# A change to a kernel

A Trainium2 kernel in raw Bass. Each change is traced through the code before it is run; then its result is given, and at the end why.

## The inputs

From the reference program:

~~~python
kernel_name = 'mk_vit_tower_cls_d1_tok_img512_r4_04ffef'
~~~

The reference program's inputs, by name, type and shape:

~~~text
x: float32 [64, 2, 104, 104]
cls_tok: float32 [1, 1, 128]
L0_tok_gamma: float32 [10, 104, 104]
L0_tok_beta: float32 [10, 104, 104]
L0_tok_W: float32 [128, 10, 8, 8]
L0_tok_b: float32 [128]
L0_attn_x_mark_enc: float32 [32, 128, 4]
L0_attn_x_dec: float32 [32, 64, 128]
L0_attn_x_mark_dec: float32 [32, 64, 4]
L0_attn_edge_index: int32 [2, 1024]
L0_attn_W1: float32 [1, 4]
L0_attn_b1: float32 [4]
L0_attn_W2: float32 [4, 4]
L0_attn_b2: float32 [4]
L0_attn_Wp: float32 [128, 640]
L0_attn_bp: float32 [128]
L0_ffn_ln_g: float32 [128]
L0_ffn_ln_b: float32 [128]
L0_ffn_Wq: float32 [128, 128]
L0_ffn_Wk: float32 [128, 128]
L0_ffn_Wv: float32 [128, 128]
L0_ffn_Wo: float32 [128, 128]
L0_ffn_qn_g: float32 [64]
L0_ffn_kn_g: float32 [64]
L0_ffn_gate_W: float32 [128, 8]
L0_ffn_gate_b: float32 [8]
L0_ffn_W1: float32 [8, 128, 512]
L0_ffn_b1: float32 [8, 512]
L0_ffn_W2: float32 [8, 512, 128]
L0_ffn_b2: float32 [8, 128]
~~~

## The kernel

This version passes the check below. Parts that the changes do not touch are left out, as marked.

~~~python
from contextlib import ExitStack
import concourse.bass as bass
from concourse import mybir
F32 = mybir.dt.float32
F16 = mybir.dt.float16
I32 = mybir.dt.int32
ALU = mybir.AluOpType
ACT = mybir.ActivationFunctionType
AX = mybir.AxisListType
B, C, S = 64, 2, 104
HP, PATCH = 4, 8
NP = S // PATCH
FRAME = S + 2 * HP
NG1 = FRAME // PATCH
SHIFTS = 5
D = 128
TOK = NP * NP + 1
NB = 4
G = B // NB
T = NB * TOK
TH = T // 2
QC = TOK // 2
TILES = T // QC
H, DH = 2, 64
E, FF = 8, 512
CH = FF // D
SLOTS = E * CH
GATE_PARTS = ((0, 1), (1, 4), (4, E))
LAG = 3
NHID, NPART = 3, 4
# ... lines 31 to 47 left out
           "roots2": 33, "cast": 34, "hx": 36, "hx_lo": 36}
QK_0 = {"q": 38, "sums_q": 40, "k": 40, "sums_k": 42, "root0": 44, "root1": 44, "root2": 44, "wide": 45,
        "cast": 46, "kn": 48}
FIRST_1 = {"fix0": 46, "fix1": 47, "fix2": 48, "fix3": 49, "mean": 50, "dev": 52, "sq": 53, "var": 54, "root0": 56,
# ... lines 52 to 65 stand in the diff
KP = C * PATCH * PATCH
R1, R0 = 4, 3
COL_B1, COL_TB, COL_BP, COL_LNG, COL_LNB, COL_CLS, COL_QN, COL_KN = 0, 32, 33, 34, 35, 36, 37, 38
PACK_A = {"gamma": SHIFTS * NP * NP, "conv_w": SHIFTS * D}
PACK_B = {"beta": SHIFTS * NP * NP, "cols": 39, "scal": 28, "wp": 5 * D, "wv": D, "wo": D,
          "wqk": 2 * D, "gate_w": E, "gate_b": E, "b2": E}
def vit_tower(nc, first1, first0, cells1, cells0, pack_a, pack_b, edge, w1, w2, out):
    with ExitStack() as ctx:
        def sb(name, shape, dt=F32):
            return ctx.enter_context(nc.sbuf_tensor(name, shape, dt))
        def sem(name):
            return ctx.enter_context(nc.semaphore(name))
        bank = [ctx.enter_context(nc.psum_tensor(f"pair{i}", [128, 2, 512], F32)) for i in range(4)]
        hid_ps = bank[0:2]
        eo_ps = bank[2]
        fr_ps = bank[3]
# ... lines 82 to 91 left out
        for name, layout in (("pack_a", PACK_A), ("pack_b", PACK_B)):
            whole = sb(name + "_sb", [128, sum(layout.values())])
# ... lines 94 to 98 left out
        gam, conv_w, beta, cols, scal = (packs[n] for n in ("gamma", "conv_w", "beta", "cols", "scal"))
        wp_t, wv_s, wo_s, wqk_s = (packs[n] for n in ("wp", "wv", "wo", "wqk"))
# ... lines 101 to 114 left out
        adj_h, adj_l, plain_h, plain_l = (sb(n, [128, D], F16) for n in ("adj_h", "adj_l", "plain_h", "plain_l"))
        gcn_m = sb("gcn_m", [128, 4 * D])
        gcn_c = sb("gcn_c", [128, 1])
        wqk_h, wqk_l = (sb(n, [128, 2 * D], F16) for n in ("wqk_h", "wqk_l"))
        wv_h, wv_l = (sb(n, [128, D], F16) for n in ("wv_h", "wv_l"))
# ... lines 120 to 142 left out
        def take(n, whole=area):
# ... lines 144 to 179 left out
        N1, N0 = NG1 * BZ, NP * BZ
        sum_x, sum_sq, rim_x, rim_sq = (take(N1) for _ in range(4))
        sq1 = [take(N1) for _ in range(2)]
        row1 = [take(N1) for _ in range(R1)]
        row0 = [take(N0) for _ in range(R0)]
        xg = [take(N0) for _ in range(XG)]
        assert at[0] <= AREA, at[0]
# ... lines 187 to 193 stand in the diff
        all1_in, all0_in, mul_a, shift_a, conv_a, tok_a, sums_a, edge_step, rim_step = map(
            sem, ("all1_in", "all0_in", "mul_a", "shift_a", "conv_a", "tok_a", "sums_a", "edge_step", "rim_step"))
        part_step, part_ps, img_step = ([sem(f"{n}{k}") for k in "az"] for n in ("part_step", "part_ps", "img_step"))
        shift_done = sem("shift_done")
        pe_prep, act_prep, dve_prep, pool_prep = map(sem, ("pe_prep", "act_prep", "dve_prep", "pool_prep"))
        stat_step, mul_done = map(sem, ("stat_step", "mul_done"))
        conv_done, tok_done = map(sem, ("conv_done", "tok_done"))
        mean_ps, dev_ready, sq_ready, var_ps = map(sem, ("mean_ps", "dev_ready", "sq_ready", "var_ps"))
        var_out, root_ready, root_step, root_cast = (
            {kind: sem(f"{n}_{kind}") for kind in ROOTS}
            for n in ("var_out", "root_ready", "root_step", "root_cast"))
        tokh_ready, tokl_ready, xn_ready, xnh_ready, xnl_ready = map(
            sem, ("tokh_ready", "tokl_ready", "xn_ready", "xnh_ready", "xnl_ready"))
        g_ps, h1_ready, gcn_ps, h2_ready = map(sem, ("g_ps", "h1_ready", "gcn_ps", "h2_ready"))
        mean2_ps, dev2_ready, sq2_ready, var2_ps = map(sem, ("mean2_ps", "dev2_ready", "sq2_ready", "var2_ps"))
        hx_ready, hxh_ready, hxl_ready, split_step = map(sem, ("hx_ready", "hxh_ready", "hxl_ready", "split_step"))
# ... lines 210 to 218 left out
        gate_in = [sem(f"gate_in{n}") for n in range(len(GATE_PARTS))]
        hid_ps_ready, hid_ready, hhi_act, hhi_dve = map(sem, ("hid_ps_ready", "hid_ready", "hhi_act", "hhi_dve"))
        hlo_ready, chunk_used, tmp_ready = map(sem, ("hlo_ready", "chunk_used", "tmp_ready"))
        half_used, half_ready, base_done, out_done = map(sem, ("half_used", "half_ready", "base_done", "out_done"))
        PREP_PE, PREP_ACT, PREP_DVE = 8, 7, 22
# ... lines 224 to 230 left out
        def score_ps_at(b):
            return hid_ps[b // 2][0:QC, :, (b % 2) * 3 * QC:(b % 2 + 1) * 3 * QC]
        def hi_on_act(slot):
            return slot % CH > 0
        def his(g, slot):
            return g * (SLOTS - E) + len([n for n in range(slot) if hi_on_act(n)])
        def steps_in(slots, slot):
# ... lines 238 to 245 stand in the diff
        @block.sync
        def _(sp):
# ... lines 248 to 254 stand in the diff
                if p >= R0:
                    sp.wait_ge(mul_done, SHIFTS * (p - R0 + 1))
                sp.dma_start(row0[p % R0], cells0[p]).then_inc(row0_in[p % R0], 16)
            def weights(e):
                if e >= 2:
                    sp.wait_ge(wlo_done, 2 * (e - 1))
                for k, w in enumerate((w1, w2)):
                    sp.dma_start(staged[e][k], w[:, e * FF:(e + 1) * FF]).then_inc(w_in[e], 16)
            sp.dma_start(all0, first0).then_inc(all0_in, 16)
            sp.dma_start(all1, first1).then_inc(all1_in, 16)
            sp.dma_start(packs["pack_b"][:, :], pack_b).then_inc(pack_b_in, 16)
# ... lines 266 to 271 stand in the diff
                if p == W_ROW:
                    sp.wait_ge(pe_prep, PREP_PE)
                    sp.wait_ge(dve_prep, PREP_DVE)
                    weights(0)
# ... lines 276 to 278 left out
            def gates(g, later=True):
                sp.wait_ge(gt_ready, g + 1)
                sp.dma_start(gate_dram, gt_t[:, :]).then_inc(gate_out, 16)
                sp.wait_ge(gate_out, 16 * (g + 1))
                if later:
                    sp.wait_ge(tmp_ready, g * E)
                for n, (e0, e1) in enumerate(GATE_PARTS):
                    sp.dma_start(gbc[:, e0 * T:e1 * T], gate_dram[e0 * TILES:e1 * TILES, :].rearrange("r q -> (r q)")
                                 .partition_broadcast(128)).then_inc(gate_in[n], 16)
# ... lines 288 to 301 left out
        def _(pool):
# ... lines 303 to 309 left out
            for n, v in enumerate((EPS_TOK, EPS_LN, EPS_LN * EPS_LN, EPS_L2)):
# ... lines 311 to 317 left out
            pool.affine_select(out=mask[:, :], in_=mask[:, :], compare_op=ALU.is_ge, fill=MASKED,
                               base=0, pattern=[[-1, QC]], channel_multiplier=1).then_inc(pool_prep, 1)
            pool.memset(mean_16[:, :], 1.0 / D).then_inc(pool_prep, 1)
            pool.wait_ge(pool_prep, 15)
# ... lines 322 to 336 stand in the diff
            def split(e):
                pool.wait_ge(w_in[e], 32)
                for k, (hi, lo) in enumerate(((w1h, w1l), (w2h, w2l))):
                    w, src = slice(e * FF, (e + 1) * FF), staged[e][k]
# ... lines 341 to 349 stand in the diff
                    pool.wait_ge(tmp_ready, g * E + e + 1)
                    if e == 0:
                        pool.wait_ge(base_done, 16 * (g + 1))
                    if e or later:
                        pool.wait_ge(out_done, 16 * (g * E + e))
                    if g == 0 and e + 4 < E:
                        split(e + 4)
                    pool.dma_start(out[:, g * T:(g + 1) * T], tmp[e % 2], accum_op=ALU.add).then_inc(out_done, 16)
                    if e == 1 and ahead:
                        tokens_lo(g + 2)
            for g in range(G):
                weigh(g, later=g > 0, ahead=g < G - 2)
        @block.scalar
        def _(act):
            act.dma_start(edge_i[:, :], edge).then_inc(edge_in, 16)
            act.dma_start(packs["pack_a"][:, :], pack_a).then_inc(pack_a_in, 16)
            def prep_evac(p):
# ... lines 367 to 374 left out
                if p == 4:
                    act.wait_ge(pe_prep, 4)
                    nc.scalar.activation(adj, hid_ps[0][:, 0, 0:128], ACT.Copy).then_inc(act_prep, 1)
                if p == 5:
                    act.wait_ge(pe_prep, 6)
                    nc.scalar.activation(gcn_c[:, :], hid_ps[0][:, 0, 128:129], ACT.Identity,
                                         bias=col(COL_BP)).then_inc(act_prep, 1)
                if p == 6:
                    act.wait_ge(pe_prep, 8)
                    nc.scalar.activation(att_b[:, 0:3], hid_ps[0][:, 0, 256:259], ACT.Copy).then_inc(act_prep, 1)
                    act.wait_ge(dve_prep, PREP_DVE)
                    nc.scalar.activation(att_b[:, 3:4], hid_ps[0][:, 0, 256:257], ACT.Identity,
                                         scale=gq[:, 1:2]).then_inc(act_prep, 1)
            def squares(a):
                act.wait_ge(row1_in[a % R1], 16 * (a // R1 + 1))
                if a == 0:
                    nc.scalar.activation(sum_sq, row1[0], ACT.Square).then_inc(xsq_done, 1)
# ... lines 392 to 398 stand in the diff
                for n, func in enumerate((ACT.Copy, ACT.Square)):
                    for b in range(BA):
                        if n:
                            act.wait_ge(sums_a, b + 1)
                        nc.scalar.activation(junk[b], all1.rearrange("p (c b) -> p b c", b=BA)[:, b, :], func,
                                             accum_out=stats[0][:, n * BA + b:n * BA + b + 1]).then_inc(sums_a, 1)
            def tokens_first(c):
                r0, r1 = CHUNKS[c]
                act.wait_ge(conv_a, c + 1)
                dst = ht[:, 0:BA * TOK].rearrange("p (b t) -> p t b", t=TOK)[:, 1 + r0 * NP:1 + r1 * NP, :]
                nc.scalar.activation(dst, chunk_ps(c).rearrange("p (j b) -> p j b", b=BA), ACT.Copy).then_inc(tok_a, 1)
            def tokens_out(p, j):
# ... lines 411 to 417 stand in the diff
                                     bias=eps[0:QC, at:at + 1], scale=scale).then_inc(var_out[kind], 1)
            def early(g, step):
                if step == "tok_hi":
                    act.wait_ge(fixed, NB * (g + 1))
                    nc.scalar.activation(two(part_h), tokens(g), ACT.Copy).then_inc(tokh_ready, 1)
# ... lines 423 to 427 left out
                if step[:4] == "relu":
                    c = int(step[4])
                    act.wait_ge(g_ps, g + 1)
                    nc.scalar.activation(two(h1[:, c * T:(c + 1) * T]), halves(fr_ps), ACT.Relu,
                                         bias=scal[:, 4 + c:5 + c], scale=scal[:, c:c + 1]).then_inc(h1_ready, 1)
# ... lines 433 to 478 left out
            def attention(g, later, ahead):
                for b in range(NB):
                    values_evac(g, b, later)
                for b in range(NB):
                    exps(g, b)
                nc.scalar.activation(primer[:, :], eps[0:1, 0:1], ACT.Gelu_apprx_tanh)
                o_evac(g, 0)
                y_evac(g, 0)
                o_evac(g, 1)
                y_evac(g, 1)
                if ahead:
                    graph(g + 1, "sq2")
                act.wait_ge(lg_step, 3 * (g + 1))
                nc.scalar.activation(lge[:, :], lg[:, :], ACT.Tanh, scale=0.5).then_inc(lge_ready, 1)
# ... lines 493 to 523 left out
            sums_first()
            act.wait_ge(pack_b_in, 16)
            nc.scalar.activation(ht[:, :].rearrange("p (b t) -> p t b", t=TOK)[:, 0, :],
                                 col(COL_CLS).broadcast_to([128, B]), ACT.Copy).then_inc(tok_a, 1)
# ... lines 528 to 538 stand in the diff
                        tokens_out(p, j)
                if n in ACT_PREP:
# ... lines 541 to 551 stand in the diff
            ffn(G - 2, False)
            attention(G - 1, True, False)
            for slot in range(SLOTS):
                experts(G - 1, slot)
        @block.tensor
        def _(pe):
            mm, tr = nc.tensor.matmul, nc.tensor.transpose
            def prepare(p):
                if p == 1:
# ... lines 561 to 563 left out
                    for n, src in enumerate((gam, beta)):
                        for s in range(SHIFTS):
                            last = mm(hid_ps[0][:, n, 0:NP * NP], conv_w[:, s * D:(s + 1) * D],
                                      src[:, s * NP * NP:(s + 1) * NP * NP], start=(s == 0), stop=(s == SHIFTS - 1))
# ... lines 568 to 579 left out
                if p == 4:
                    pe.wait_ge(act_prep, 4)
                    mm(hid_ps[1][:, 0, :], adj, wp_t[:, D:5 * D], start=True, stop=True).then_inc(pe_prep, 1)
                    for k in range(4):
                        last = mm(hid_ps[0][:, 0, D:D + 1], wp_t[:, (k + 1) * D:(k + 2) * D], scal[:, 24 + k:25 + k],
                                  start=(k == 0), stop=(k == 3))
                    last.then_inc(pe_prep, 1)
                if p == 5:
                    pe.wait_ge(act_prep, 5)
                    mm(hid_ps[0][:, 0, 2 * D:2 * D + 1], wqk_s[:, 0:D], col(COL_LNB), start=True, stop=True)
                    mm(hid_ps[0][:, 0, 2 * D + 1:2 * D + 2], wqk_s[:, D:2 * D], col(COL_LNB), start=True, stop=True).then_inc(pe_prep, 1)
                    mm(hid_ps[0][:, 0, 2 * D + 2:2 * D + 3], wv_s, col(COL_LNB), start=True, stop=True).then_inc(pe_prep, 1)
            def conv_first():
                for shift in range(SHIFTS):
                    pe.wait_ge(mul_a, shift + 1)
                    for c, (r0, r1) in enumerate(CHUNKS):
                        last = mm(chunk_ps(c), conv_w[:, shift * D:(shift + 1) * D],
                                  ag[shift % 2][:, r0 * NP * BA:r1 * NP * BA],
                                  start=(shift == 0), stop=(shift == SHIFTS - 1))
                        if shift == SHIFTS - 1:
                            last.then_inc(conv_a, 1)
                    if shift < SHIFTS - 1:
                        last.then_inc(shift_a, 1)
            def conv(n):
                p, shift = divmod(n, SHIFTS)
                pe.wait_ge(mul_done, n + 1)
# ... lines 606 to 614 stand in the diff
                if shift < SHIFTS - 1:
                    last.then_inc(shift_done, 1)
            def image_stats(part, n, ps):
                pe.wait_ge(part_step[part], 3)
                mm(ps, count_m[:, :], stats[part][:, 0:2 * n], start=True, stop=True).then_inc(part_ps[part], 1)
            def both(lhs, rhs, start=True, stop=True):
                for j in range(2):
                    last = mm(fr_ps[:, j, 0:TH], lhs, rhs[:, j, :], start=start, stop=stop)
                return last
# ... lines 624 to 627 left out
            def means(src):
                for t in range(TILES):
                    last = mm(fr_ps[0:QC, 0, t:t + 1], src[:, t * QC:(t + 1) * QC], mean_m[:, 0:1],
                              start=True, stop=True)
                return last
            def cast_roots(g, kind):
# ... lines 634 to 637 left out
                for t in range(TILES):
# ... lines 639 to 643 left out
                    last = tr(fr_ps[:, t // NB, (t % NB) * QC:(t % NB + 1) * QC], rows, ident[0:QC, 0:QC])
                last.then_inc(root_cast[kind], 1)
            def early(g, step, later=True):
# ... lines 647 to 651 left out
                if step == "mean" and later:
# ... lines 653 to 660 left out
                    cast_roots(g, "ln1")
                if step == "edges":
                    pe.wait_ge(split_step, 2)
                    pe.wait_ge(xnl_ready, g + 1)
# ... lines 665 to 671 stand in the diff
                    last = both(gcn_m[:, step * D:(step + 1) * D], two(h1[:, step * T:(step + 1) * T]),
                                start=False, stop=(step == 3))
                    if step == 3:
                        last.then_inc(gcn_ps, 1)
# ... lines 676 to 683 left out
            def of_hx(c):
                both(wqk_h[:, c:c + D], two(xh_h), stop=False)
                both(wqk_h[:, c:c + D], two(xh_l), start=False, stop=False)
                return both(wqk_l[:, c:c + D], two(xh_h), start=False)
            def queries_keys(g, step):
                def sums(n, src):
                    for t in range(TILES):
                        c = SUMS_AT + 2 * (n * TILES + t)
                        last = mm(fr_ps[0:QC, 0, c:c + 2], src[:, t * QC:(t + 1) * QC],
# ... lines 693 to 697 left out
                if step == "sums_q":
                    pe.wait_ge(ss_ready, 2 * g + 1)
                    pe.wait_ge(q_ready, g + 1)
                    sums(0, sqq)
                if step == "k":
                    of_hx(D).then_inc(k_ps, 1)
                if step == "sums_k":
                    pe.wait_ge(k_ready, g + 1)
                    pe.wait_ge(ss_ready, 2 * (g + 1))
                    sums(1, sqk).then_inc(ss_ps, 1)
                if step == "cast":
                    cast_roots(g, "qk")
            def values(g, b, later):
                if b == 0 and later:
                    pe.wait_ge(hhi_act, his(g, 0) - 1)
                if b == 2 and later:
                    pe.wait_ge(hhi_act, his(g, 0))
                for k in range(2):
                    t = 2 * b + k
                    for n, (x_part, w_part) in enumerate(((xh_h, wv_h), (xh_l, wv_h), (xh_h, wv_l))):
                        last = mm(hid_ps[b // 2][0:QC, b % 2, k * D:(k + 1) * D],
                                  x_part[:, t * QC:(t + 1) * QC], w_part[:, :], start=(n == 0), stop=(n == 2))
                last.then_inc(vp_ps, 1)
            def scores(g, m):
# ... lines 722 to 724 left out
                for b in (2 * m, 2 * m + 1):
                    ps = score_ps_at(b)
                    for c in range(2):
                        w = (c + 1) * QC
                        for h in range(H):
                            p = slice(h * DH, (h + 1) * DH)
                            mm(ps[:, h, c * QC:c * QC + w], qs[p, (2 * b + c) * QC:(2 * b + c + 1) * QC],
                               kb[p, b * TOK:b * TOK + w], start=(b == 2 * m and c == 0), stop=False)
                for h in range(H):
                    corners = hid_ps[m][0:QC, h, 0:2 * 3 * QC].rearrange("p (i j n) -> p i j n", i=2, j=3)[:, :, 0:3:2, :]
                    last = mm(corners, identb[:, :], mask[:, :].unsqueeze(1).unsqueeze(1).broadcast_to([QC, 2, 2, QC]),
                              start=False, stop=True)
                last.then_inc(score_ps, 1)
            def turn_probs(g, b, later):
# ... lines 739 to 743 left out
                for n in range(3 * H):
                    last = tr(eo_ps[0:QC, b % 2, n * QC:(n + 1) * QC],
                              probs[:, b * SCORE + n * QC:b * SCORE + (n + 1) * QC], ident[0:QC, 0:QC])
                last.then_inc(pt_ps, 1)
            def weigh(g, b):
                pe.wait_ge(pt_ready, g * NB + b + 1)
                for k in range(2):
                    for h in range(H):
# ... lines 752 to 754 left out
                        last = mm(hid_ps[0][h * DH:(h + 1) * DH, b // 2, y0 + k * QC:y0 + TOK], vp[:, v0:v0 + DH],
# ... lines 756 to 764 left out
            def attention(g, later, ahead):
                def graph_of(*steps):
                    if ahead:
                        for step in steps:
                            graph(g + 1, step)
                for b in range(LAG if later else 0, NB):
                    values(g, b, later)
                scores(g, 0)
                graph_of("plain", 0)
                scores(g, 1)
                graph_of(1, 2)
                turn_probs(g, 0, later)
                turn_probs(g, 1, later)
                graph_of(3)
                weigh(g, 0)
                turn_probs(g, 2, later)
                weigh(g, 1)
                turn_probs(g, 3, later)
                weigh(g, 2)
                project(g, 0)
                weigh(g, 3)
                graph_of("mean2")
                project(g, 1)
                pe.wait_ge(pt_ready, NB * (g + 1))
                for t in range(TILES):
                    if t % NB == 0:
                        pe.wait_ge(y_ready, 2 * g + t // NB + 1)
                    last = mm(eo_ps[0:QC, 0, t * E:(t + 1) * E], y32[:, t * QC:(t + 1) * QC], gate_ws,
                              start=True, stop=True)
                last.then_inc(logit_ps, 1)
            def experts_in(g, slot):
# ... lines 796 to 803 left out
                for j in range(2):
                    if slot == 0:
                        pe.wait_ge(yl_ready, 2 * g + j + 1)
                    for i, (lhs, rhs) in enumerate(((w1h, yh), (w1h, yl), (w1l, yh))):
                        last = mm(hid_ps[slot % 2][:, j, 0:TH], lhs[:, w], rhs[:, j * TH:(j + 1) * TH],
                                  start=(i == 0), stop=(i == 2))
                last.then_inc(hid_ps_ready, 1)
            def experts_out(g, m):
# ... lines 812 to 820 left out
                for j in range(2):
                    if j and m and m % CH == 0:
                        pe.wait_ge(tmp_ready, g * E + m // CH)
                    for i, (lhs, rhs) in enumerate(((w2h, hh[m % NPART]), (w2h, hl[m % NPART]), (w2l, hh[m % NPART]))):
                        last = mm(eo_ps[:, j, 0:TH], lhs[:, w], rhs[:, j * TH:(j + 1) * TH],
# ... lines 826 to 846 left out
            def chain(n):
# ... lines 848 to 853 left out
                for step in steps_in(FIRST_1, n):
                    early(1, step, later=False)
            conv_first()
            prepare(1)
            for n in range(POINTS):
                conv(n)
                if n == 1:
                    pe.wait_ge(tok_a, 1 + len(CHUNKS))
                    image_stats(0, BA, fr_ps[:, 0, 0:2 * BA])
                chain(n)
                if n in PE_PREP:
# ... lines 865 to 873 stand in the diff
            ffn(G - 2, False)
            attention(G - 1, True, False)
            for slot in range(SLOTS + LAG):
                if slot < SLOTS:
# ... lines 878 to 883 left out
        def _(dve):
            v = nc.vector
            def prepare(p):
# ... lines 887 to 894 left out
                if p == 1:
                    dve.wait_ge(pe_prep, 2)
                    v.tensor_reduce(deg[:, 0:1], hid_ps[1][:, 0, 0:D], AX.X, ALU.add).then_inc(dve_prep, 1)
                if p == 2:
                    dve.wait_ge(act_prep, 3)
                    v.reciprocal(deg[:, 2:3], deg[:, 1:2]).then_inc(dve_prep, 1)
                    dve.wait_ge(dve_prep, 2)
                    v.tensor_scalar(adj_n, hid_ps[1][:, 0, 0:D], deg[:, 2:3], None, ALU.mult).then_inc(dve_prep, 1)
                if p == 3:
                    dve.wait_ge(pe_prep, 3)
                    v.tensor_scalar(adj_t[:, :], hid_ps[1][:, 1, 0:D], deg[:, 2:3], None, ALU.mult).then_inc(dve_prep, 1)
                    dve.wait_ge(dve_prep, 4)
# ... lines 907 to 915 stand in the diff
                            if k == 0:
                                v.tensor_scalar(dst, src, w, None, ALU.mult).then_inc(dve_prep, 1)
# ... lines 918 to 939 stand in the diff
                cells = all1.rearrange("p (i j b) -> p i j b", i=NG1, b=BA)
                centre = all0.rearrange("p (i j b) -> p i j b", i=NP, b=BA)
                for shift, (src, r, c) in enumerate(((centre, 0, 0), (cells, 1, 0), (cells, 1, 1), (cells, 0, 0), (cells, 0, 1))):
                    if shift == 1:
                        dve.wait_ge(all1_in, 16)
                    if shift >= 2:
                        dve.wait_ge(shift_a, shift - 1)
                    gv = gam_v[:, shift].unsqueeze(3).broadcast_to([128, NP, NP, BA])
                    v.tensor_tensor(ag[shift % 2].rearrange("p (i j b) -> p i j b", i=NP, b=BA),
                                    src[:, r:r + NP, c:c + NP, :], gv, ALU.mult).then_inc(mul_a, 1)
            def sums_first():
                cells = all1.rearrange("p (i j b) -> p i j b", i=NG1, b=BA)
                rim = edge_a.rearrange("p (n k c b) -> p n k c b", n=2, k=4, b=BA)
                side, corners, rims = (stats[0][:, k * BA:(k + 2) * BA].rearrange("p (n b) -> p n b", n=2) for k in (2, 4, 6))
                whole = stats[0][:, 0:2 * BA]
                v.tensor_copy(rim[:, 0, 0:2], cells[:, 0:NG1:NP, :, :]).then_inc(edge_step, 1)
                v.tensor_copy(rim[:, 0, 2:4], cells[:, :, 0:NG1:NP, :].rearrange("p i k b -> p k i b")).then_inc(edge_step, 1)
                dve.wait_ge(edge_step, 2)
                half = 4 * NG1 * BA
                v.tensor_tensor(edge_a[:, half:], edge_a[:, 0:half], edge_a[:, 0:half], ALU.mult).then_inc(edge_step, 1)
                dve.wait_ge(edge_step, 3)
                v.tensor_reduce(rims, edge_a.rearrange("p (n c b) -> p n b c", n=2, b=BA), AX.X, ALU.add).then_inc(edge_step, 1)
                v.tensor_tensor(side, rim[:, :, 0, 0, :], rim[:, :, 0, NP, :], ALU.add).then_inc(edge_step, 1)
                v.tensor_tensor(corners, rim[:, :, 1, 0, :], rim[:, :, 1, NP, :], ALU.add).then_inc(edge_step, 1)
                dve.wait_ge(edge_step, 6)
                v.tensor_tensor(side, side, corners, ALU.add).then_inc(part_step[0], 1)
                dve.wait_ge(part_step[0], 1)
                v.scalar_tensor_tensor(side, rims, -2.0, side, ALU.mult, ALU.add).then_inc(part_step[0], 1)
# ... lines 968 to 983 stand in the diff
                v.scalar_tensor_tensor(side_sums, side_sums, -2.0, rims, ALU.mult, ALU.add).then_inc(part_step[1], 1)
                dve.wait_ge(part_step[1], 2)
                v.scalar_tensor_tensor(stat[:, 0:2 * BZ], sums, 5.0, side_sums, ALU.mult, ALU.add).then_inc(part_step[1], 1)
            def image_factors(part, n, b0, ps):
                mean, var, root, half = (stats[part][:, (k + 2) * n:(k + 3) * n] for k in range(4))
                scale, shift, step = img[:, b0:b0 + n], img[:, B + b0:B + b0 + n], img_step[part]
                dve.wait_ge(part_ps[part], 1)
                v.tensor_copy(mean, ps[:, 0:n]).then_inc(step, 1)
                dve.wait_ge(step, 1)
                v.tensor_tensor(half, mean, mean, ALU.mult).then_inc(step, 1)
                dve.wait_ge(step, 2)
                v.tensor_tensor(var, ps[:, n:2 * n], half, ALU.subtract).then_inc(step, 1)
                dve.wait_ge(step, 3)
                v.tensor_scalar(var, var, EPS_TOK, None, ALU.add).then_inc(step, 1)
                dve.wait_ge(step, 4)
                v.tensor_scalar(root.bitcast(I32), var.bitcast(I32), -0.5, float(RSQRT_SEED),
                                ALU.mult, ALU.add).then_inc(step, 1)
                for k in range(3):
                    dve.wait_ge(step, 5 + 3 * k)
                    v.scalar_tensor_tensor(half, root, -0.5, root, ALU.mult, ALU.mult).then_inc(step, 1)
                    dve.wait_ge(step, 6 + 3 * k)
                    v.tensor_tensor(half, half, var, ALU.mult).then_inc(step, 1)
                    dve.wait_ge(step, 7 + 3 * k)
                    v.scalar_tensor_tensor(scale if k == 2 else root, half, 1.5, root, ALU.add, ALU.mult).then_inc(step, 1)
                dve.wait_ge(step, 14)
                v.scalar_tensor_tensor(shift, mean, -1.0, scale, ALU.mult, ALU.mult).then_inc(step, 1)
            def gammas(n):
                p, shift = divmod(n, SHIFTS)
                upper, lower = row1[p % R1], row1[(p + 1) % R1]
                src, c0 = ((row0[p % R0], 0), (lower, 0), (lower, 1), (upper, 0), (upper, 1))[shift]
# ... lines 1014 to 1019 left out
                if n >= XG:
                    q, last = divmod(n - XG, SHIFTS)
# ... lines 1022 to 1101 left out
            def normalise(g, b):
# ... lines 1103 to 1105 left out
                for c in range(2):
                    for h in range(H):
# ... lines 1108 to 1110 left out
                        last = v.tensor_scalar(p, p, rs[:, n:n + 1], None, ALU.mult)
# ... lines 1112 to 1123 left out
            def attention(g, later, ahead):
                maxima(g, 0)
                maxima(g, 1)
                normalise(g, 0)
                normalise(g, 1)
                turned(g, 0)
                normalise(g, 2)
                turned(g, 1)
                normalise(g, 3)
                if ahead:
                    graph(g + 1, "h2")
                turned(g, 2)
                turned(g, 3)
                y_parts(g, 0)
                if ahead:
                    graph(g + 1, "dev2")
                y_parts(g, 1)
                dve.wait_ge(logit_ps, g + 1)
                lg3 = lg[:, :].rearrange("p (t e) -> p t e", e=E)
                v.tensor_tensor(lg3, eo_ps[0:QC, 0, 0:TILES * E].rearrange("p (t e) -> p t e", e=E),
                                gate_bs.unsqueeze(1).broadcast_to([QC, TILES, E]), ALU.add).then_inc(lg_step, 1)
                dve.wait_ge(lg_step, 3 * g + 1)
                v.tensor_reduce(gm[:, 0:TILES], lg3, AX.X, ALU.max).then_inc(lg_step, 1)
                dve.wait_ge(lg_step, 3 * g + 2)
                v.tensor_tensor(lg3, lg3, gm[:, 0:TILES].unsqueeze(2).broadcast_to([QC, TILES, E]),
                                ALU.subtract).then_inc(lg_step, 1)
                dve.wait_ge(lge_ready, g + 1)
                lge3 = lge[:, :].rearrange("p (t e) -> p t e", e=E)
                v.tensor_scalar(lg[:, :], lge[:, :], -1.0, 1.0, ALU.mult, ALU.add).then_inc(gate_step, 1)
                dve.wait_ge(gate_step, 6 * g + 1)
                v.reciprocal(lg[:, :], lg[:, :]).then_inc(gate_step, 1)
                dve.wait_ge(gate_step, 6 * g + 2)
                v.scalar_tensor_tensor(lge[:, :], lge[:, :], 1.0, lg[:, :], ALU.add, ALU.mult).then_inc(gate_step, 1)
                dve.wait_ge(gate_step, 6 * g + 3)
                v.tensor_reduce(gm[:, TILES:2 * TILES], lge3, AX.X, ALU.add).then_inc(gate_step, 1)
                dve.wait_ge(gate_step, 6 * g + 4)
                v.reciprocal(gm[:, 0:TILES], gm[:, TILES:2 * TILES]).then_inc(gate_step, 1)
                dve.wait_ge(gate_step, 6 * g + 5)
                v.tensor_tensor(gts[:, :].rearrange("p (e t) -> p t e", e=E), lge3,
                                gm[:, 0:TILES].unsqueeze(2).broadcast_to([QC, TILES, E]),
                                ALU.mult).then_inc(gate_step, 1)
            def gates(g, step, later):
                if step == "turned":
                    dve.wait_ge(gt_ps, g + 1)
                    if later:
                        dve.wait_ge(gate_out, 16 * g)
                    v.tensor_copy(gt_t[:, :], eo_ps[0:E * TILES, 0, 0:QC]).then_inc(gt_ready, 1)
# ... lines 1171 to 1188 stand in the diff
                    if j:
                        dve.wait_ge(chunk_used, g * SLOTS + (e + 1) * CH)
                    v.scalar_tensor_tensor(tmp[e % 2][:, j * TH:(j + 1) * TH], eo_ps[:, j, 0:TH], b2_s[:, e:e + 1],
                                           gbc[:, e * T + j * TH:e * T + (j + 1) * TH], ALU.add, ALU.mult).then_inc(done, 1)
            def expert_slot(g, slot, later):
                if slot >= LAG and (slot - LAG) % CH == CH - 1:
                    weigh(g, (slot - LAG) // CH, later)
                if slot < SLOTS:
                    experts(g, slot)
            def ffn(g, successor=True, ahead=True, later=True):
                for slot in range(SLOTS + LAG):
                    expert_slot(g, slot, later)
                    for step in steps_in(GATE_SLOTS, slot):
                        gates(g, step, later)
# ... lines 1203 to 1210 left out
            def chain(n):
                for step in steps_in(FIRST_0, n):
                    if step == "tail":
                        image_factors(0, BA, 0, fr_ps[:, 0, 0:2 * BA])
                        dve.wait_ge(img_step[0], 15)
                        dve.wait_ge(tok_a, 1 + len(CHUNKS))
                        dve.wait_ge(act_prep, 2)
# ... lines 1218 to 1223 left out
                for step in steps_in(FIRST_1, n):
                    early(1, step)
            prepare(0)
            gammas_first()
# ... lines 1228 to 1244 stand in the diff
            with dve.Fori(2, G - 1) as g:
                ffn(g - 1)
                attention(g, True, True)
            ffn(G - 2, ahead=False)
            attention(G - 1, True, False)
# ... lines 1250 to 1295 left out
~~~

## The check

Each version is built for the chip and then run in the instruction-level simulator with its race detector on. The run must end, and the outputs must be finite and agree with the reference within bounds. A version can fail by a data race, a semaphore race, a deadlock, NaN or inf, wrong values, a read of memory that it has not written, or a refusal by the build. The simulator fills memory that was never written with NaN and refuses most reads of bytes that still belong to an earlier tile.

## Change 1, to the kernel above

~~~diff
--- before.py
+++ after.py
@@ -52,14 +52,17 @@
            "root1": 56, "root2": 56, "cast": 57, "xn": 59, "xn_lo": 59, "edges": 61, "relu0": 62, "relu1": 62,
            "relu2": 62, "relu3": 62}
 RSQRT_SEED = 0x5F3759DF
-W_ROW = 8
+W_ROW = 6
+W_SPLIT = (9, 11)
 BA = 2 * NB
 BZ = B - BA
 CHUNKS = ((0, 4), (4, 7), (7, 10), (10, NP))
 CELLS = ((0, 7), (7, NP))
 XG = 6
+ALONE = 4
 PE_PREP = {7: 2, 10: 3, 14: 4, 19: 5}
-DVE_PREP = {4: 1, 6: 2, 9: 3, 17: 5}
+DVE_PREP = {4: 1, 6: 2, 9: 3, 17: 5, 18: 6, 20: 7, 25: 8, 28: 9}
+DVE_SUMS = {60: 0, 61: 1, 62: 2, 63: 3, 64: 4}
 ACT_PREP = {3: 3, 11: 4, 15: 5, 20: 6}
 MASKED = -1e30
 COUNT = C * SHIFTS * S * S
@@ -187,7 +190,7 @@
         consts_ready, pack_a_in, pack_b_in, edge_in = map(sem, ("consts_ready", "pack_a_in", "pack_b_in", "edge_in"))
         row1_in = [sem(f"row1_in{k}") for k in range(R1)]
         row0_in = [sem(f"row0_in{k}") for k in range(R0)]
-        xsum_done, xsq_done, sqsum_done = map(sem, ("xsum_done", "xsq_done", "sqsum_done"))
+        xrow_in, xsum_done, xsq_done, sqsum_done = map(sem, ("xrow_in", "xsum_done", "xsq_done", "sqsum_done"))
         fix_step, fixed = map(sem, ("fix_step", "fixed"))
         whi_done, wlo_done, oh_step = map(sem, ("whi_done", "wlo_done", "oh_step"))
         w_in = [sem(f"w_in{e}") for e in range(E)]
@@ -238,8 +241,9 @@
             return [step for step, n in slots.items() if n == slot]
         def chunk_ps(c):
             return (eo_ps, fr_ps)[c // 2][:, c % 2, 0:(CHUNKS[c][1] - CHUNKS[c][0]) * NP * BA]
-        def cells_ps(j):
-            return eo_ps[:, j, 0:(CELLS[j][1] - CELLS[j][0]) * BZ]
+        def cells_ps(p, j):
+            pair = hid_ps[0] if p > ALONE and p % 2 else eo_ps
+            return pair[:, j, 0:(CELLS[j][1] - CELLS[j][0]) * BZ]
         POINTS = NP * SHIFTS
         LATE = range(POINTS, POINTS + 20)
         block = ctx.enter_context(nc.Block())
@@ -248,7 +252,6 @@
             def load1(a):
                 if a >= R1:
                     sp.wait_ge(mul_done, SHIFTS * (a - R1 + 1))
-                    sp.wait_ge(xsum_done, a - R1 + 2)
                     sp.wait_ge(xsq_done, a - R1 + 2)
                 sp.dma_start(row1[a % R1], cells1[a]).then_inc(row1_in[a % R1], 16)
             def load0(p):
@@ -266,6 +269,8 @@
             load0(0)
             load1(1)
             load1(0)
+            for dst in (sum_x, rim_x):
+                sp.dma_start(dst, cells1[0]).then_inc(xrow_in, 16)
             for p in range(1, NP):
                 load1(p + 1)
                 load0(p)
@@ -322,15 +327,6 @@
             pool.tensor_copy(ident16[:, :], ident[:, :]).then_inc(pool_prep, 1)
             pool.wait_ge(pool_prep, 16)
             pool.tensor_copy(identb[:, :], ident[0:QC, 0:QC]).then_inc(consts_ready, 1)
-            for a in range(NG1):
-                pool.wait_ge(row1_in[a % R1], 16 * (a // R1 + 1))
-                if a == 0:
-                    pool.tensor_copy(sum_x, row1[0]).then_inc(xsum_done, 1)
-                    pool.tensor_copy(rim_x, row1[0]).then_inc(xsum_done, 1)
-                else:
-                    pool.wait_ge(xsum_done, a + 1)
-                    pool.tensor_tensor(sum_x, sum_x, row1[a % R1], ALU.add).then_inc(xsum_done, 1)
-            pool.tensor_tensor(rim_x, rim_x, row1[NP % R1], ALU.add).then_inc(xsum_done, 1)
             def tokens_lo(g):
                 pool.wait_ge(tokh_ready, g - 1)
                 pool.tensor_tensor(two(part_l), tokens(g), two(part_h), ALU.subtract).then_inc(tokl_ready, 1)
@@ -341,9 +337,26 @@
                     pool.tensor_copy(hi[:, w], src).then_inc(whi_done, 1)
                     pool.wait_ge(whi_done, 2 * e + k + 1)
                     pool.tensor_tensor(lo[:, w], src, hi[:, w], ALU.subtract).then_inc(wlo_done, 1)
-            pool.wait_ge(part_step[0], 3)
-            pool.wait_ge(conv_a, len(CHUNKS))
-            for e in range(4):
+            for a in range(1, NG1):
+                if a == 1:
+                    pool.wait_ge(xrow_in, 32)
+                else:
+                    pool.wait_ge(xsum_done, 16 * (a - 1))
+                pool.dma_start(sum_x, cells1[a], accum_op=ALU.add).then_inc(xsum_done, 16)
+                if a == NP:
+                    pool.dma_start(rim_x, cells1[a], accum_op=ALU.add).then_inc(rim_step, 16)
+                pool.wait_ge(xsq_done, a + 2)
+                if a > 1:
+                    pool.wait_ge(sqsum_done, 16 * (a - 1))
+                pool.dma_start(sum_sq, sq1[a % 2], accum_op=ALU.add).then_inc(sqsum_done, 16)
+                if a == NP:
+                    pool.dma_start(rim_sq, sq1[a % 2], accum_op=ALU.add).then_inc(rim_step, 16)
+                if a in W_SPLIT:
+                    if a == W_SPLIT[0]:
+                        pool.wait_ge(part_step[0], 3)
+                        pool.wait_ge(conv_a, len(CHUNKS))
+                    split(W_SPLIT.index(a))
+            for e in range(len(W_SPLIT), 4):
                 split(e)
             def weigh(g, later=True, ahead=True):
                 for e in range(E):
@@ -392,7 +405,7 @@
                     nc.scalar.activation(rim_sq, row1[0], ACT.Square).then_inc(xsq_done, 1)
                     return
                 if a >= 3:
-                    act.wait_ge(sqsum_done, a - 2)
+                    act.wait_ge(sqsum_done, 16 * (a - 2))
                 nc.scalar.activation(sq1[a % 2], row1[a % R1], ACT.Square).then_inc(xsq_done, 1)
             def sums_first():
                 act.wait_ge(all1_in, 16)
@@ -411,7 +424,7 @@
                 act.wait_ge(conv_done, 2 * p + j + 1)
                 t0, t1 = (1 + p * NP + c for c in CELLS[j])
                 dst = ht[:, BA * TOK:].rearrange("p (b t) -> p t b", t=TOK)[:, t0:t1, :]
-                nc.scalar.activation(dst, cells_ps(j).rearrange("p (j b) -> p j b", b=BZ), ACT.Copy).then_inc(tok_done, 1)
+                nc.scalar.activation(dst, cells_ps(p, j).rearrange("p (j b) -> p j b", b=BZ), ACT.Copy).then_inc(tok_done, 1)
             def var_evac(g, kind, ready, n, scale, at, first=0):
                 act.wait_ge(ready, g + 1)
                 nc.scalar.activation(root_in[:, ROOTS[kind]], fr_ps[0:QC, 0, first:first + n], ACT.Identity,
@@ -528,11 +541,12 @@
             for c in range(len(CHUNKS)):
                 tokens_first(c)
             squares(0)
+            squares(1)
             prep_evac(2)
             for n in range(POINTS):
                 p, shift = divmod(n, SHIFTS)
-                if shift == 0:
-                    squares(p + 1)
+                if shift == 0 and p + 2 < NG1:
+                    squares(p + 2)
                 chain(n)
                 if shift == SHIFTS - 1:
                     for j in range(2):
@@ -541,11 +555,9 @@
                     prep_evac(ACT_PREP[n])
             for n in LATE:
                 chain(n)
-            act.wait_ge(xsum_done, NG1 + 2)
-            act.wait_ge(sqsum_done, NG1)
             act.wait_ge(mul_done, POINTS)
+            act.wait_ge(stat_step, 8)
             attention(0, False, True)
-            act.wait_ge(stat_step, 8)
             with act.Fori(1, G - 1) as g:
                 ffn(g - 1, True)
                 attention(g, True, True)
@@ -606,9 +618,13 @@
                 for j, (c0, c1) in enumerate(CELLS):
                     if shift == 0 and p == 0:
                         pe.wait_ge(tok_a, 1 + 2)
-                    if shift == 0 and p:
+                    if shift == 0 and 0 < p <= ALONE:
                         pe.wait_ge(tok_done, 2 * (p - 1) + j + 1)
-                    last = mm(cells_ps(j), conv_w[:, shift * D:(shift + 1) * D], xg[n % XG][:, c0 * BZ:c1 * BZ],
+                    if shift == 0 and p == ALONE + 1:
+                        pe.wait_ge(act_prep, PREP_ACT)
+                    if shift == 0 and p > ALONE + 1:
+                        pe.wait_ge(tok_done, 2 * (p - 2) + j + 1)
+                    last = mm(cells_ps(p, j), conv_w[:, shift * D:(shift + 1) * D], xg[n % XG][:, c0 * BZ:c1 * BZ],
                               start=(shift == 0), stop=(shift == SHIFTS - 1))
                     if shift == SHIFTS - 1:
                         last.then_inc(conv_done, 1)
@@ -665,7 +681,7 @@
                     of_xn(adj_h[:, :], adj_l[:, :]).then_inc(g_ps, 1)
             def graph(g, step):
                 if step == "plain":
-                    pe.wait_ge(split_step, 8)
+                    pe.wait_ge(split_step, 4)
                     pe.wait_ge(h1_ready, 4 * (g + 1))
                     of_xn(plain_h[:, :], plain_l[:, :], stop=False)
                 if step in range(4):
@@ -865,9 +881,10 @@
                     prepare(PE_PREP[n])
             for n in LATE:
                 chain(n)
+            pe.wait_ge(h1_ready, 8)
+            image_stats(1, BZ, fr_ps[:, 1, 0:2 * BZ])
+            pe.wait_ge(tok_done, 2 * NP)
             attention(0, False, True)
-            pe.wait_ge(dev2_ready, 2)
-            image_stats(1, BZ, fr_ps[:, 1, 0:2 * BZ])
             with pe.Fori(1, G - 1) as g:
                 ffn(g - 1, True)
                 attention(g, True, True)
@@ -907,9 +924,9 @@
                     v.tensor_copy(adj_h[:, :], adj_t[:, :]).then_inc(split_step, 1)
                     dve.wait_ge(split_step, 1)
                     v.tensor_tensor(adj_l[:, :], adj_t[:, :], adj_h[:, :], ALU.subtract).then_inc(split_step, 1)
-                if p == 5:
+                if p in (5, 6):
                     dve.wait_ge(pe_prep, 5)
-                    for k in range(4):
+                    for k in (2 * p - 10, 2 * p - 9):
                         src = hid_ps[1][:, 0, k * D:(k + 1) * D]
                         for c in range(4):
                             dst, w = gcn_m[:, c * D:(c + 1) * D], scal[:, 8 + 4 * c + k:9 + 4 * c + k]
@@ -918,22 +935,16 @@
                             else:
                                 dve.wait_ge(dve_prep, 4 + 4 * (k - 1) + c + 1)
                                 v.scalar_tensor_tensor(dst, src, w, dst, ALU.mult, ALU.add).then_inc(dve_prep, 1)
-                    for n, (src, hi, lo) in enumerate((
-                            (wqk_s, wqk_h, wqk_l), (wv_s, wv_h, wv_l), (wp_t[:, 0:D], plain_h, plain_l))):
-                        v.tensor_copy(hi[:, :], src).then_inc(split_step, 1)
-                        dve.wait_ge(split_step, 2 * n + 3)
-                        v.tensor_tensor(lo[:, :], src, hi[:, :], ALU.subtract).then_inc(split_step, 1)
+                if p in (7, 8, 9):
+                    src, hi, lo = ((wp_t[:, 0:D], plain_h, plain_l), (wqk_s, wqk_h, wqk_l), (wv_s, wv_h, wv_l))[p - 7]
+                    v.tensor_copy(hi[:, :], src).then_inc(split_step, 1)
+                    dve.wait_ge(split_step, 2 * p - 11)
+                    v.tensor_tensor(lo[:, :], src, hi[:, :], ALU.subtract).then_inc(split_step, 1)
+                if p == 7:
                     v.tensor_scalar(gq[:, 0:1], col(COL_QN), float(DH) ** 0.5, None, ALU.mult).then_inc(dve_prep, 1)
                     dve.wait_ge(dve_prep, 21)
                     v.tensor_tensor(gq[:, 1:2], gq[:, 0:1], col(COL_KN), ALU.mult).then_inc(dve_prep, 1)
             gam_v = gam.rearrange("p (s i j) -> p s i j", s=SHIFTS, i=NP)
-            def square_sum(a):
-                dve.wait_ge(xsq_done, a + 2)
-                if a >= 2:
-                    dve.wait_ge(sqsum_done, a - 1)
-                v.tensor_tensor(sum_sq, sum_sq, sq1[a % 2], ALU.add).then_inc(sqsum_done, 1)
-                if a == NP:
-                    v.tensor_tensor(rim_sq, rim_sq, sq1[a % 2], ALU.add).then_inc(sqsum_done, 1)
             def gammas_first():
                 dve.wait_ge(pack_a_in, 16)
                 dve.wait_ge(all0_in, 16)
@@ -968,16 +979,22 @@
                 dve.wait_ge(part_step[0], 2)
                 dve.wait_ge(sums_a, 2 * BA)
                 v.scalar_tensor_tensor(whole, whole, 5.0, stats[0][:, 2 * BA:4 * BA], ALU.mult, ALU.add).then_inc(part_step[0], 1)
-            def sums_rest():
+            def sums_rest(k):
                 stat = stats[1]
-                dve.wait_ge(xsum_done, NG1 + 2)
-                dve.wait_ge(sqsum_done, NG1)
-                sums, rims, side_sums, side_rims = (stat[:, k * 2 * BZ:(k + 1) * 2 * BZ] for k in (1, 2, 3, 0))
-                for n, (whole, rim) in enumerate(((sum_x, rim_x), (sum_sq, rim_sq))):
-                    for a, full, side in ((whole, sums, side_sums), (rim, rims, side_rims)):
-                        v.tensor_reduce(full[:, n * BZ:(n + 1) * BZ], a.rearrange("p (c b) -> p b c", b=BZ),
-                                        AX.X, ALU.add).then_inc(stat_step, 1)
-                        v.tensor_tensor(side[:, n * BZ:(n + 1) * BZ], a[:, 0:BZ], a[:, N1 - BZ:N1], ALU.add).then_inc(stat_step, 1)
+                sums, rims, side_sums, side_rims = (stat[:, n * 2 * BZ:(n + 1) * 2 * BZ] for n in (1, 2, 3, 0))
+                if k < 4:
+                    if k == 0:
+                        dve.wait_ge(xsum_done, 16 * NP)
+                    if k == 1:
+                        dve.wait_ge(sqsum_done, 16 * NP)
+                    if k == 2:
+                        dve.wait_ge(rim_step, 32)
+                    n, a = k % 2, (sum_x, sum_sq, rim_x, rim_sq)[k]
+                    full, side = (sums, side_sums) if k < 2 else (rims, side_rims)
+                    v.tensor_reduce(full[:, n * BZ:(n + 1) * BZ], a.rearrange("p (c b) -> p b c", b=BZ),
+                                    AX.X, ALU.add).then_inc(stat_step, 1)
+                    v.tensor_tensor(side[:, n * BZ:(n + 1) * BZ], a[:, 0:BZ], a[:, N1 - BZ:N1], ALU.add).then_inc(stat_step, 1)
+                    return
                 dve.wait_ge(stat_step, 8)
                 v.scalar_tensor_tensor(rims, rims, -2.0, side_rims, ALU.mult, ALU.add).then_inc(part_step[1], 1)
                 dve.wait_ge(part_step[1], 1)
@@ -1171,18 +1188,19 @@
             def experts(g, slot):
                 n = g * SLOTS + slot
                 dve.wait_ge(hid_ready, n + 1)
-                if slot >= NPART:
-                    dve.wait_ge(chunk_used, n - NPART + 1)
                 if hi_on_act(slot):
                     dve.wait_ge(hhi_act, his(g, slot + 1))
                 else:
+                    if slot >= NPART:
+                        dve.wait_ge(chunk_used, n - NPART + 1)
                     v.tensor_copy(hh[slot % NPART], hid[slot % NHID]).then_inc(hhi_dve, 1)
                     dve.wait_ge(hhi_dve, g * E + slot // CH + 1)
                 v.tensor_tensor(hl[slot % NPART], hid[slot % NHID], hh[slot % NPART], ALU.subtract).then_inc(hlo_ready, 1)
             def weigh(g, e, later):
                 dve.wait_ge(half_used, g * E + e + 1)
-                part = [n for n, (e0, e1) in enumerate(GATE_PARTS) if e0 <= e < e1][0]
-                dve.wait_ge(gate_in[part], 16 * (g + 1))
+                for n, (e0, e1) in enumerate(GATE_PARTS):
+                    if e == e0:
+                        dve.wait_ge(gate_in[n], 16 * (g + 1))
                 if e >= 2 or later:
                     dve.wait_ge(out_done, 16 * (g * E + e - 1))
                 for j, done in enumerate((half_ready, tmp_ready)):
@@ -1228,17 +1246,16 @@
             sums_first()
             for n in range(POINTS):
                 gammas(n)
-                if n % SHIFTS == SHIFTS - 1:
-                    square_sum(n // SHIFTS + 1)
                 chain(n)
                 if n in DVE_PREP:
                     prepare(DVE_PREP[n])
+                if n in DVE_SUMS:
+                    sums_rest(DVE_SUMS[n])
             for n in LATE:
                 chain(n)
-            sums_rest()
-            attention(0, False, True)
             dve.wait_ge(tok_done, 2 * NP)
             image_factors(1, BZ, BA, fr_ps[:, 1, 0:2 * BZ])
+            attention(0, False, True)
             dve.wait_ge(img_step[1], 15)
             ffn(0, later=False)
             attention(1, True, True)
~~~

### Trace

1. Hunks in order.
 - Constants: `W_ROW` 8→6, new `W_SPLIT`, `ALONE`, more `DVE_PREP` points, and `DVE_SUMS`.
 - New semaphore `xrow_in`.
 - `cells_ps(p, j)` alternates `eo_ps` and `hid_ps[0]` for odd p > 4.
 - SP: the `xsum_done` wait leaves `load1`; DMAs seed `sum_x` and `rim_x`.
 - Pool: elementwise sums become accumulating DMAs; two splits are interleaved.
 - ACT: `sqsum_done` counts in 16s, squares run one row earlier, waits before `attention(0)` change.
 - PE: `conv` waits change, `plain` waits `split_step` 4, `image_stats(1)` moves before `attention(0)`.
 - DVE: `prepare` is cut up, `square_sum` removed, `sums_rest` split, `experts`/`weigh` waits thinned, `image_factors(1)` moved before `attention(0)`.

2. Sizes: NP = 13, FRAME = 112, NG1 = 14, POINTS = 65, TOK = 170, QC = 85, T = 680, TH = 340, BA = 8, BZ = 56.

3. Accumulation into `sum_x`. Two SP DMAs bring `xrow_in` to 32, the full total, which Pool awaits at a = 1. At a = 2 Pool waits `xsum_done` 16, and at a = 13 it waits 192. The final count is 16*13 = 208, which `sums_rest(0)` awaits as `16 * NP`. The Trainium skill's DMA page requires the earlier DMA's full completion before another accumulate on the same bytes; these waits provide it. Both sides are F32 and the issuer is Pool, the engine allowed to accumulate.

4. `sum_sq`. `squares(0)` writes the seeds and brings `xsq_done` to 2, so `xsq_done >= a + 2` covers `squares(a)`. `squares(3)` overwrites `sq1[1]` after `sqsum_done` 16, the DMA of a = 1. `squares(13)` waits 176, the DMA of a = 11. The `rim_sq` DMA at a = 13 reads `sq1[1]`, which no later square rewrites. `rim_step` reaches 16 + 16 = 32, and k = 2 awaits the whole total.

5. Does removing `xsum_done` from `load1` expose `row1`? Pool now reads `cells1` in DRAM, so `row1` readers are DVE and ACT only, covered by `mul_done` and `xsq_done`.

6. Can the interleaved splits deadlock? At p = 6 SP waits `pe_prep` 8 and `dve_prep` 22. PE reaches 8 at n = 19. On DVE, prepares 1, 2, 3 give 1, 3, 4; 5 and 6 give 12 and 20; 7 gives 22 at n = 20. Rows through p = 6 are already issued, so DVE reaches n = 20. Pool's `split(0)` follows issue of accumulation a = 9 and `split(1)` follows a = 11. ACT's `squares(13)` needs accumulation 11, already issued. The line issuing `weights(1)` is left out; even at the end of the row loop, SP needs `mul_done` 50, which does not depend on Pool passing `split(1)`. No cycle shows.

7. Does `weights(0)` overwrite sources of splits 8 and 9? `dve_prep` 22 no longer covers the `wqk` and `wv` splits at n = 25 and 28. The addresses of `staged` are left out, so no finding follows.

8. `split_step`: `adj` gives 2, `plain` 3 and 4, `wqk` 5 and 6, `wv` 7 and 8. The waits `2 * p - 11` are 3, 5, 7. `plain` needs 4, matching the new order. The query path starts at point 38, after DVE's `hx` work at 36, which follows prepare 9 at 28. Its waits are partly left out.

9. Alternating cell banks. p = 5 writes `hid_ps[0]` after `act_prep` 7, the last reader of prep there. p = 6 writes `eo_ps` after `tok_done` 9 + j, the evacuation of p = 4. p = 7 waits 11 + j, the evacuation of p = 5. ACT reads through the same `cells_ps(p, j)`. `attention(0)` starts after `tok_done` 26, releasing both pairs.

10. Is `fr_ps` free for the moved `image_stats(1)`? Group 1's ReLUs at point 62 bring `h1_ready` to 8, which PE awaits. `part_step[1]` 3 comes from DVE at n = 64, and `sums_rest(4)` waits `stat_step` 8. The matmul writes `fr_ps[:, 1, 0:112]`, so the write side closes.

11. Who holds that result until DVE has read it? DVE reads it in `image_factors(1, ...)`: `v.tensor_copy(mean, ps[:, 0:n])`, then after `img_step` 2, `v.tensor_tensor(var, ps[:, n:2 * n], half, ALU.subtract)`. PE goes on to `attention(0, False, True)`: values, `scores(0, 0)`, then `graph_of("plain", 0)`. As `ahead` is true, `graph(1, "plain")` runs
 `pe.wait_ge(split_step, 4)`, `pe.wait_ge(h1_ready, 4 * (g + 1))`, `of_xn(plain_h, plain_l, stop=False)`.
 Both waits hold already: 4 since n = 20, and 8 because PE awaited it before the statistics. The graph result occupies `fr_ps[:, j, 0:340]`, as `halves(fr_ps)` and `both` show, so j = 1 covers columns 0:112.

12. Does an indirect path order the read first? `pe.wait_ge(tok_done, 2 * NP)` is an ACT event. `values(0, b, False)` skips its printed waits. ACT entered attention on `mul_done` 65 and `stat_step` 8, both signalled before `image_factors(1)`. DVE's next products for PE, maxima and probabilities, first matter at `turn_probs`, after `plain`. No printed PE wait names `img_step[1]`. Three lines opening `scores` are left out; its natural inputs, `qs`, `kb` and freed value banks, come from earlier DVE steps or ACT.

13. The old order: `image_stats` came after `attention(0)`, behind `dev2_ready` 2, so group 1's graph had finished with `fr_ps`. The move reverses this and brings no guard with it. Value matmuls and evacuations lie between, so the read probably comes first in time, but that is not an order. The PSUM page says two engines on one bank and quadrant must be kept apart by semaphores, as hardware does not arbitrate.

14. Remaining places. `experts` drops `chunk_used` for ACT slots: `hhi_act` is DVE's remaining gate, and ACT must itself wait before rewriting the same `hh` slot; those lines are left out. `weigh` waits each gate part at e = 0, 1, 4, and later e follow on the same queue. `image_factors` reads part 1 statistics after `part_ps[1]`.

15. Weighing: accumulation, bank alternation and counts close. The one open access is PE's `plain` write over bank 1 of `fr_ps` against DVE's reads of the image statistics, unordered in every printed line. The forecast is a data race there, at the start of `attention(0)`, with residual doubt over the hidden lines in `scores`.

Verdict before the run: it fails with a data race (chance of passing: 36 in 100).

### Result

The version failed with a data race.

~~~text
PsumBankConflict: PSUM bank conflict (core 0): PE WRITE(pair3) and the earlier DVE READ(pair3) both use PSUM bank 7, partitions 0-31, and nothing orders them: the earlier instruction is DVE instruction #225 and engine PE is only synchronized with DVE instructions through #222.
Prior Instruction I-4782 : DVE TensorTensor wait:S[img_stepz]>=2 out=[dt.float32@statz_set+168:[[560, 128], [1, 56]]] in=[dt.float32@pair3_set+568:[[1024, 128], [1, 56]], dt.float32@statz_set+280:[[560, 128], [1, 56]]] op=AluOpType.subtract  update:S[img_stepz]++1
Current Instruction I-2213 :  PE Matmult out=[dt.float32@pair3_set+512:[[1024, 128], [1, 340]]] in=[dt.float16@area_set+15300:[[47600, 128], [1, 340]], dt.float16@plain_h_set:[[128, 128], [1, 128]]] start_tensor_calc=True stop_tensor_calc=False tile_size=(128, 128) tile_position=(0, 0) 
~~~

## Trying a fix

Steps 11 to 13 found this fault. DVE instruction #225 reads `pair3` columns 568 to 623 after `img_stepz` 2, while PE's `plain_h` matmul I-2213 writes columns 512 to 851, synchronized only through #222. PE needs `img_step[1]` 3.

~~~diff
--- before.py
+++ after.py
@@ -885,4 +885,5 @@
             image_stats(1, BZ, fr_ps[:, 1, 0:2 * BZ])
             pe.wait_ge(tok_done, 2 * NP)
+            pe.wait_ge(img_step[1], 3)
             attention(0, False, True)
             with pe.Fori(1, G - 1) as g:
~~~

The third increment of `img_step[1]` comes from the subtract itself, the last PSUM read of `image_factors`, and the wait precedes every matmul of `attention(0)`. DVE needs only `tok_done` 26 and `part_ps[1]` there, neither behind the new wait, so no cycle arises. The fourth increment follows DVE's own wait for 3. The risk left is a hidden second fault, in the overlap of `staged` or in the thinned expert waits. Chance of passing: 80 in 100.

The patched version passed the check.

The run confirms that the wait closes the reported pair and that nothing else fails the check; the patched version was not run on a chip. It cures the fault but adds more order than needed: `values` and `scores(0, 0)` write `hid_ps`, yet they now also wait for DVE's subtract, so their overlap with it is given up. A narrower place is `graph` for group 1 alone, before the product of step `"plain"`. The moved statistics stay.

## Why change 1 failed

The rule, from the PSUM page and the message, is that two engines on one bank and quadrant need a semaphore order. A wait that was met before the read began supplies none. Before the change, `image_stats` stood after `attention(0, False, True)` and `dev2_ready` 2, so this graph pass was already behind it.

A chip has the same hazard: the skill page says hardware does not arbitrate, and the write also replaces the statistics. Whether the two would overlap in time was not run.

The trace in hindsight. Step 11 decided it, by pairing the DVE reads with the `plain` product. Step 12 found no printed PE wait on `img_step[1]` but left doubt over the opening of `scores`; the message settles that. Steps 7, 8 and 14 also left points to unprinted lines (`staged` addresses, query waits, ACT's wait before rewriting `hh`). The patched version leaves those places alone and passed, so the check found no fault in them. The copy's read, also suspected in step 11, is not named by the message; it is likely unordered too, and the wait for the subtract covers it.

To carry over. When a PSUM result is moved into a bank, or to a time, where another stage also uses that bank, check the consumer's last read against the next writer of that bank, not only that the bank was free for the write. Test whether that writer's waits are already satisfied by earlier events.
